# A change to a kernel

A Trainium2 kernel in Tile for eight cores. Each change is traced through the code before it is run; then its result is given, and at the end why.

## The inputs

From the reference program:

~~~python
kernel_name = 'mk_early_fusion_d1_tok_img768_r4_a8b857'
~~~

The reference program's inputs, by name, type and shape, before any split over the cores:

~~~text
x: bfloat16 [32, 224, 224, 3]
txt: bfloat16 [32, 77, 192]
L0_tok_W: bfloat16 [3840, 192]
L0_tok_b: bfloat16 [192]
L0_attn_ln_w: bfloat16 [192]
L0_attn_w_comp: bfloat16 [192, 128]
L0_attn_w_qkv: bfloat16 [128, 576]
L0_attn_w_reso: bfloat16 [128, 48]
L0_attn_qn_w: bfloat16 [16]
L0_attn_kn_w: bfloat16 [16]
L0_attn_w_outgate: bfloat16 [128, 192]
L0_attn_head_decay: bfloat16 [12]
L0_attn_temperature: bfloat16 [1]
L0_attn_w_proj: bfloat16 [192, 192]
L0_attn_memn_w: bfloat16 [192]
L0_attn_ffn_ln_w: bfloat16 [192]
L0_attn_w1: bfloat16 [192, 512]
L0_attn_w2: bfloat16 [192, 512]
L0_attn_w3: bfloat16 [512, 192]
L0_ffn_router_w: bfloat16 [8, 192]
L0_ffn_w1: bfloat16 [8, 192, 768]
L0_ffn_b1: bfloat16 [8, 768]
L0_ffn_w2: bfloat16 [8, 768, 192]
L0_ffn_b2: bfloat16 [8, 192]
~~~

## The kernel

This version passes the check below. Parts that the changes do not touch are left out, as marked.

~~~python
from contextlib import ExitStack, nullcontext
import numpy as np
import concourse.bass as bass
import concourse.tile as tile
from concourse import mybir
F32 = mybir.dt.float32
F16 = mybir.dt.float16
BF16 = mybir.dt.bfloat16
I32 = mybir.dt.int32
ALU = mybir.AluOpType
ACT = mybir.ActivationFunctionType
AX = mybir.AxisListType
ENG = mybir.EngineType
CORES = ("core_a", "core_b", "hbm")
BLOCKS = ((0, 1), (2, 3), (4, 5), (6, 7), (8,))
NB = len(BLOCKS)
ATTN_AT, ATTN_LEN = (0, 12, 35, 60, 85), (50, 60, 60, 60, 55)
MOE_AT, MOE_LEN = {0: 50, 1: 75, 4: 150}, {0: 30, 1: 30, 4: 15}
SPARSE = (2, 3)
SPARSE_AT, SPARSE_LEN = 122, 50
T0 = BLOCKS[SPARSE[0]][0]
NS = sum(len(BLOCKS[b]) for b in SPARSE)
NSLOT = (2 * 128 * NS - 8) // 128 + 8
ROW = 256
NCOL = 1152
def input_shard_spec():
    return {
        "x": (CORES, None, None, None),
        "txt": (CORES, None, None),
    }
def _constants():
    p = np.arange(128)
    ident = np.eye(128)
    causal = (p[:, None] <= p[None, :]).astype(np.float64)
    block = causal * ((p[:, None] // 32) == (p[None, :] // 32))
    km = np.zeros((128, 4, 17))
    km[p, p // 32, :] = (p % 32 < 16)[:, None]
    c16 = np.concatenate([ident, causal, block, km.reshape(128, -1)], axis=1).astype(np.float16)
    pos = np.stack([p, 128 + p, 256 + p % 32], 1)
    inv = 1.0 / 10000.0 ** (np.arange(0, 16, 2) / 16.0)
    fr = pos[:, :, None] * inv[None, None, :]
    cos = np.concatenate([np.cos(fr), np.cos(fr)], -1)
    sin = np.concatenate([-np.sin(fr), np.sin(fr)], -1)
    misc = -np.stack([(p % 16 < 8), (p % 16 >= 8)], 1).astype(np.float64)
    c32 = np.concatenate(
        [cos.reshape(128, -1), sin.reshape(128, -1), pos + 1.0, misc], axis=1
    ).astype(np.float32)
    return c16, c32
def kernel(tc: tile.TileContext, ins: dict, outs: list) -> None:
    nc = tc.nc
    out = outs[0]
    V, A, G, PE = nc.vector, nc.scalar, nc.gpsimd, nc.tensor
    c16_np, c32_np = _constants()
    c16_d = nc.inline_tensor(c16_np, name="c16_tab")
    c32_d = nc.inline_tensor(c32_np, name="c32_tab")
    def bc(ap, axis, n):
        ap = ap.unsqueeze(axis)
        shape = list(ap.shape)
        shape[axis] = n
        return ap.to_broadcast(shape)
    with (
        tc.sbuf_pool(name="const", bufs=1) as cp,
        tc.sbuf_pool(name="big", bufs=1) as bp,
        tc.tile_pool(name="dram", bufs=1, space=bass.MemoryType.DRAM) as dp_,
        tc.psum_pool(name="psa", bufs=3) as pa_pool,
        tc.psum_pool(name="psb", bufs=2) as pb_pool,
        tc.psum_pool(name="psd", bufs=1) as pd_pool,
        tc.psum_pool(name="psw", bufs=2) as pw_pool,
    ):
        def ps(dtype=F32, b=1):
            pool = pb_pool if b % 2 else pa_pool
            return pool.tile([128, 512 if dtype == F32 else 1024], dtype, name="ps_t", tag="ps")
        def ps2():
            return pw_pool.tile([128, 512], F32, name="pw_t", tag="pw")
        def psd():
            return pd_pool.tile([128, 512], F32, name="pd_t", tag="pd")
        stack = ExitStack()
        patch = ExitStack()
        xp_ = patch.enter_context(tc.sbuf_pool(name="patch", bufs=1))
        xs = xp_.tile([56, 2, 14, 384], BF16, name="xs")
        xv = ins["x"].rearrange("i (y t p) (g x) c -> (i y) t p g (x c)", y=14, t=2, g=14)
        xsv = xs[:].rearrange("q t g (p f) -> q t p g f", p=8)
        wraw = xp_.tile([128, 2, 15, 192], BF16, name="wraw")
        wv = ins["L0_tok_W"].rearrange("(t p k) d -> p t k d", t=2, p=128)
        txs = cp.tile([77, 4, 192], BF16, name="txs")
        c16 = cp.tile([128, c16_np.shape[1]], F16, name="c16")
        c32 = cp.tile([128, c32_np.shape[1]], F32, name="c32")
        wcb = cp.tile([96, 2, 128], BF16, name="wcb")
        wall = cp.tile([128, 816], BF16, name="wall")
        wpb = cp.tile([96, 2, 192], BF16, name="wpb")
        wfb = cp.tile([96, 2, 1024], BF16, name="wfb")
        w3b = cp.tile([128, 4, 192], BF16, name="w3b")
        rwb = cp.tile([8, 192], BF16, name="rwb")
        b2b = cp.tile([8, 192], BF16, name="b2b")
        m1a = bp.tile([128, 8, 768], BF16, name="m1a")
        m1b = bp.tile([128, 8, 768], BF16, name="m1b")
        m2 = bp.tile([128, 8, 6, 192], BF16, name="m2")
        nc.sync.dma_start(c16[:], c16_d[:])
        nc.scalar.dma_start(c32[:], c32_d[:])
        for p in range(8):
            (nc.sync, nc.scalar)[p % 2].dma_start(xsv[:, 0, p], xv[:, 0, p])
        nc.scalar.dma_start(wraw[:, 0], wv[:, 0])
        nc.scalar.dma_start(wraw[:, 1], wv[:, 1])
        for p in range(8):
            nc.sync.dma_start(xsv[:, 1, p], xv[:, 1, p])
# ... lines 106 to 126 left out
        causal = c16[:, 128:256]
        blockm = c16[:, 256:384]
        kvm = c16[:, 384:384 + 68]
        cosv = c32[:, 0:48].rearrange("p (s d) -> p s d", s=3)
        sinv = c32[:, 48:96].rearrange("p (s d) -> p s d", s=3)
        posv = c32[:, 96:99]
        nL, nR = (c32[:, 99 + j:100 + j] for j in range(2))
        def vec2(name, src):
            t = cp.tile([96, 2], BF16, name=name + "_b")
            nc.gpsimd.dma_start(t[:], src.rearrange("(m p) -> p m", p=96), allow_slow_non_contiguous=True)
            f = cp.tile([96, 2], F32, name=name)
            G.tensor_copy(f[:], t[:])
            return f
        tokb = vec2("tokb", ins["L0_tok_b"])
        lnw = vec2("lnw", ins["L0_attn_ln_w"])
        memw = vec2("memw", ins["L0_attn_memn_w"])
        ffw = vec2("ffw", ins["L0_attn_ffn_ln_w"])
        def bvec(name, src, n):
            t = cp.tile([128, n], BF16, name=name + "_b")
            nc.gpsimd.dma_start(t[:], src.partition_broadcast(128))
            f = cp.tile([128, n], F32, name=name)
            G.tensor_copy(f[:], t[:])
            return f
        qw = bvec("qw", ins["L0_attn_qn_w"][:], 16)
        kw = bvec("kw", ins["L0_attn_kn_w"][:], 16)
        hdec = bvec("hdec", ins["L0_attn_head_decay"][:], 12)
        temp = bvec("temp", ins["L0_attn_temperature"][:], 1)
        idb = cp.tile([128, 128], BF16, name="idb")
        V.tensor_copy(idb[:], id16)
        dummy = psd()
        def warm(rhs, n):
            with tc.high_priority(offset=-100000):
                for _ in range(n):
                    PE.matmul(dummy[:, 0:rhs.shape[-1]], lhsT=id16, rhs=rhs, start=True, stop=True)
        warm(c16[:, 0:452], 22)
        def rsqrt(y, x, n):
            xi = x.bitcast(I32)
            t = wk.tile([128, 72], I32, name="rs_t", tag="rs_t")
            y0 = wk.tile([128, 72], I32, name="rs_y", tag="rs_y")
            u = wk.tile([128, 72], F32, name="rs_u", tag="rs_u")
            V.tensor_scalar(t[:, :n], xi, 1, None, ALU.logical_shift_right)
            V.tensor_scalar(y0[:, :n], t[:, :n], -1.0, float(0x5F3759DF), ALU.mult, ALU.add)
            cur = y0[:, :n].bitcast(F32)
            for it in range(2):
                V.scalar_tensor_tensor(u[:, :n], cur, -0.5, x, ALU.mult, ALU.mult)
                V.tensor_tensor(u[:, :n], u[:, :n], cur, ALU.mult)
                nxt = y if it == 1 else cur
                V.scalar_tensor_tensor(nxt, u[:, :n], 1.5, cur, ALU.add, ALU.mult)
                cur = nxt
        w5 = wraw[:].rearrange("p t (k c) d -> p t k c d", k=5)
        fw, wL, wR, wG, cL, cR = (
            xp_.tile([128, 2, 3, 192], F16, name="w_" + n) for n in ("in", "l", "r", "g", "cl", "cr"))
        for t in range(2):
            W0, W1, W2, W3, W4 = (w5[:, t, k] for k in range(5))
            WP, WQ = (W1, W3) if t == 0 else (W2, W4)
            s12, s34, hp_ = (
                xp_.tile([128, 3, 192], F16, name="s%d" % n, tag="s%d" % n, bufs=2) for n in range(3))
            with tc.high_priority(offset=1000):
                G.tensor_tensor(hp_[:], W0, WP, ALU.add)
                G.tensor_tensor(wG[:, t], hp_[:], WQ, ALU.add)
            V.tensor_tensor(s12[:], W1, W2, ALU.add)
            V.tensor_tensor(s34[:], W3, W4, ALU.add)
            V.tensor_tensor(fw[:, t], W0, s12[:], ALU.add)
            V.tensor_tensor(fw[:, t], fw[:, t], s34[:], ALU.add)
            V.scalar_tensor_tensor(wL[:, t], s34[:], nL, fw[:, t], ALU.mult, ALU.add)
            V.scalar_tensor_tensor(wR[:, t], s12[:], nR, fw[:, t], ALU.mult, ALU.add)
            V.scalar_tensor_tensor(cL[:, t], WQ, nL, wG[:, t], ALU.mult, ALU.add)
            V.scalar_tensor_tensor(cR[:, t], WP, nR, wG[:, t], ALU.mult, ALU.add)
        xT = xp_.tile([128, 6, 14, 56], BF16, name="xT")
        for t in range(2):
            xg = xs[:, t].rearrange("q g (f c) -> q g c f", c=3)
            for c in range(3):
                pt = pw_pool.tile([128, 1024], BF16, name="pt", tag="pw")
                for g in range(14):
                    PE.transpose(pt[:, g * 56:(g + 1) * 56], xg[:, g, c], idb[0:56, 0:56])
                src = pt[:, 0:784].rearrange("p (g q) -> p g q", g=14)
                A.copy(xT[:, 3 * t + c], src)
                warm(xT[:, 3 * t + c].rearrange("p g q -> p (g q)")[:, 0:256], 6)
        hT = bp.tile([96, 2, NCOL], F16, name="hT")
        V.memset(hT[:, :, 1024:1152], 0.0)
        acc = {}
        for m in range(2):
            for hf in range(2):
                acc[m, hf] = ps(b=(2 * m + hf) // 3)
        started = set()
        def tmm(m, hf, oap, lhsT, rhs, last=False):
            st = (m, hf) not in started
            started.add((m, hf))
            PE.matmul(oap, lhsT=lhsT, rhs=rhs, start=st, stop=last, skip_group_check=True)
        for ck in range(6):
            t, c = divmod(ck, 3)
            gs = slice(1, 14) if t == 0 else slice(0, 13)
            ge = 0 if t == 0 else 13
            xv4 = xT[:, ck].rearrange("p g (i y) -> p g i y", y=14)
            last = ck == 5
            for m in range(2):
                ms = slice(96 * m, 96 * m + 96)
                a0_, a1_ = (acc[m, hf][0:96, 0:392].rearrange("p (g i y) -> p g i y", g=7, i=4) for hf in range(2))
                tmm(m, 0, a0_[:, 1:7, :, gs], fw[:, t, c, ms], xv4[:, 1:7, :, gs])
                tmm(m, 1, a1_[:, 0:6, :, gs], fw[:, t, c, ms], xv4[:, 7:13, :, gs])
                tmm(m, 0, a0_[:, 0, :, gs], wL[:, t, c, ms], xv4[:, 0, :, gs])
                tmm(m, 1, a1_[:, 6, :, gs], wR[:, t, c, ms], xv4[:, 13, :, gs])
                tmm(m, 0, a0_[:, 1:7, :, ge], wG[:, t, c, ms], xv4[:, 1:7, :, ge])
                tmm(m, 1, a1_[:, 0:6, :, ge], wG[:, t, c, ms], xv4[:, 7:13, :, ge])
                tmm(m, 0, a0_[:, 0, :, ge], cL[:, t, c, ms], xv4[:, 0, :, ge], last)
                tmm(m, 1, a1_[:, 6, :, ge], cR[:, t, c, ms], xv4[:, 13, :, ge], last)
        for m in range(2):
            hv = hT[:, m, 0:1024].rearrange("p (i t) -> p i t", i=4)[:, :, 0:196].rearrange(
                "p i (y g) -> p g i y", y=14)
            for hf in range(2):
                av = acc[m, hf][0:96, 0:392].rearrange("p (g i y) -> p g i y", g=7, i=4)
                ho = hv[:, 7 * hf:7 * hf + 7]
                if m == 0:
                    V.tensor_scalar(ho, av, tokb[:, m:m + 1], None, ALU.add)
                else:
                    A.activation(ho, av, ACT.Identity, bias=tokb[:, m:m + 1])
        tp = ps(BF16)
        tpv = tp[0:96, 0:640].rearrange("p (m i t) -> p m i t", m=2, i=4)
        for m in range(2):
# ... lines 246 to 251 left out
        wk = stack.enter_context(tc.sbuf_pool(name="work", bufs=2, reuse_waits="tile"))
        wqk = cp.tile([128, 384], BF16, name="wqk")
        G.tensor_copy(wqk[:].rearrange("p (s d h) -> p s h d", s=2, d=16),
                      wall[:, 0:384].rearrange("p (s h d) -> p s h d", s=2, h=12))
        wl = cp.tile([96, 2, 128], F16, name="wl")
        for m in range(2):
            V.tensor_scalar(wl[:, m], wcb[:, m], lnw[:, m:m + 1], 0.5, ALU.mult, ALU.mult)
        ones = cp.tile([96, 96], F16, name="ones")
        V.memset(ones[:], 1.0)
        pm = ps()
        for m in range(2):
            PE.matmul(pm[0:96, 0:128], lhsT=ones[:], rhs=wl[:, m], start=m == 0, stop=m == 1)
        wcc = cp.tile([96, 2, 128], F16, name="wcc")
        for m in range(2):
            V.scalar_tensor_tensor(wcc[:, m], pm[0:96, 0:128], -1.0 / 192.0, wl[:, m], ALU.mult, ALU.add)
        wp = cp.tile([96, 2, 192], F16, name="wp")
        wf = cp.tile([96, 2, 1024], F16, name="wf")
        for m in range(2):
            V.tensor_scalar(wp[:, m], wpb[:, m], memw[:, m:m + 1], 0.5, ALU.mult, ALU.mult)
            V.tensor_scalar(wf[:, m], wfb[:, m], ffw[:, m:m + 1], None, ALU.mult)
        rp = ps(BF16)
        PE.transpose(rp[:, 0:8], rwb[:, 0:128], idb[0:8, 0:8])
        PE.transpose(rp[0:64, 8:16], rwb[:, 128:192], idb[0:8, 0:8])
        rT = cp.tile([128, 2, 8], BF16, name="rT")
        V.tensor_copy(rT[:, 0], rp[:, 0:8])
        V.tensor_copy(rT[0:64, 1], rp[0:64, 8:16])
        ctab = cp.tile([128, 3, 2, 16, 12], F16, name="ctab")
        stab = cp.tile([128, 3, 2, 16, 12], F16, name="stab")
        for j, w in enumerate((qw, kw)):
            cw = cp.tile([128, 3, 16], F16, name="cw%d" % j)
            sw = cp.tile([128, 3, 16], F16, name="sw%d" % j)
# ... lines 283 to 287 left out
        dk = cp.tile([128, 12], F32, name="dk")
# ... lines 289 to 291 left out
        dtt = cp.tile([128, 12], F32, name="dtt")
        V.tensor_scalar(dtt[:], dk[:], -1.0, 1.0, ALU.mult, ALU.add)
        lnd = cp.tile([128, 12], F32, name="lnd")
        A.activation(lnd[:], dk[:], ACT.Ln)
        dtab = cp.tile([128, 3, 24], F32, name="dtab")
        for j in range(3):
            A.activation(dtab[:, j, 0:12], lnd[:], ACT.Exp, scale=posv[:, j:j + 1])
        dtmp = cp.tile([128, 3, 12], F32, name="dtmp")
# ... lines 300 to 302 left out
        dtb = cp.tile([128, 3, 24], BF16, name="dtb")
        V.tensor_copy(dtb[:], dtab[:])
        yTa = bp.tile([128, NCOL], F16, name="yTa")
        yTb = bp.tile([128, NCOL], F16, name="yTb")
        with tc.high_priority(offset=-1000):
            G.memset(yTb[64:128, :], 0.0)
            G.memset(yTb[64:65, :], 1.0)
        kv = bp.tile([128, 4, 2, 3, 68], BF16, name="kv")
        accs = bp.tile([128, 9, 192], F32, name="accs")
        wes = bp.tile([128, 9, 8], F32, name="wes")
        qd = bp.tile([128, 9, 24, 32], BF16, name="qd")
        vg = bp.tile([128, 9, 12, 17], F16, name="vg")
        with tc.high_priority(offset=-1000):
            G.memset(qd[:, :, :, 16:32], 0.0)
            G.memset(vg[:, :, :, 16:17], 1.0)
        res = bp.tile([128, 9, 192], BF16, name="res")
        yr = bp.tile([128, NS, ROW], F16, name="yr")
        ybuf = dp_.tile([NS * 128, ROW], F16, name="ybuf")
        obuf = dp_.tile([NSLOT * 128, 192], F32, name="obuf")
        hot = cp.tile([128, NS, 2, 8], F32, name="hot")
        rank = cp.tile([128, NS, 8], F32, name="rank")
        wk2 = cp.tile([128, NS, 2], F32, name="wk2")
        macc = cp.tile([128, NS + 1, 8], F16, name="macc")
        iti = cp.tile([128, 128], I32, name="iti")
        iota8 = cp.tile([128, 8], F32, name="iota8")
        iota128 = cp.tile([128, 128], F16, name="iota128")
        edge = cp.tile([128, NSLOT + 1], F32, name="edge")
        token = cp.tile([128, NS, 2], F32, name="token")
        slots = cp.tile([1, NSLOT], F32, name="slots")
        ones8 = cp.tile([128, 8], F32, name="ones8")
        ones128 = cp.tile([128, 128], F16, name="ones128")
        with tc.high_priority(offset=-2000):
# ... lines 335 to 341 left out
            iti2 = cp.tile([128, NS, 2], I32, name="iti2")
# ... lines 343 to 347 left out
        mhalf = cp.tile([128, 8], F32, name="mhalf")
        G.memset(mhalf[:], -0.5)
        def attn(b):
            ts = BLOCKS[b]
            TB = len(ts)
            i0 = ts[0]
            ib = slice(i0, i0 + TB)
            pb_ = slice(2, 3) if i0 == 8 else slice(0, 2)
            bcol = 128 * i0
            hx = wk.tile([128, TB, 192], F16, name="hx", tag="hx")
            hp = ps(F16, b)
            for j in range(TB):
                for m in range(2):
                    PE.transpose(hp[:, 192 * j + 96 * m:192 * j + 96 * m + 96],
                                 hT[:, m, bcol + 128 * j:bcol + 128 * j + 128], id16[0:96, 0:96])
            A.copy(hx[:].rearrange("p t d -> p (t d)"), hp[:, 0:192 * TB])
            zp = ps(b=b)
            for j in range(TB):
                for m in range(2):
                    PE.matmul(zp[:, 128 * j:128 * j + 128], lhsT=hT[:, m, bcol + 128 * j:bcol + 128 * j + 128],
                              rhs=wcc[:, m], start=m == 0, stop=m == 1, skip_group_check=True)
            st = wk.tile([128, TB, 2], F32, name="st", tag="st")
            for j in range(TB):
                s6 = wk.tile([128, 6], F32, name="s6", tag="s6", bufs=4)
                V.bn_stats(s6[:], hx[:, j])
                V.bn_aggr(st[:, j], s6[:])
            rx = wk.tile([128, 2, TB], F32, name="rx", tag="rx")
            rs = wk.tile([128, 2, TB], F32, name="rs", tag="rs")
            G.tensor_scalar(rx[:, 1], st[:, :, 1], 1.0 + 1e-6, 1e-11, ALU.mult, ALU.add)
            G.tensor_scalar(rx[:, 0], st[:, :, 1], 1e-5, None, ALU.add)
            G.tensor_tensor(rs[:], rx[:], mhalf[:, 0:2 * TB].rearrange("p (a t) -> p a t", a=2), ALU.pow)
            zh = wk.tile([128, TB, 128], F16, name="zh", tag="zh")
            V.tensor_tensor(zh[:], zp[:, 0:128 * TB].rearrange("p (t d) -> p t d", t=TB), bc(rs[:, 1], 2, 128), ALU.mult)
            tz = wk.tile([128, TB, 128], F16, name="tz", tag="tz")
            A.activation(tz[:], zh[:], ACT.Tanh)
            lat = wk.tile([128, TB, 128], F16, name="lat", tag="lat")
            V.scalar_tensor_tensor(lat[:], tz[:], 1.0, zh[:], ALU.add, ALU.mult)
            xa = wk.tile([128, TB, 192], F16, name="xa", tag="xa")
            for j in range(TB):
                G.tensor_scalar(xa[:, j], hx[:, j], st[:, j, 0:1], rs[:, 0, j:j + 1], ALU.subtract, ALU.mult)
            G.tensor_tensor(accs[:, ib], hx[:], xa[:], ALU.add)
            yield
            lp = ps(F16, b)
            for j in range(TB):
                PE.transpose(lp[:, 128 * j:128 * j + 128], lat[:, j], id16)
            latT = wk.tile([128, 128 * TB], F16, name="latT", tag="latT")
            A.copy(latT[:], lp[:, 0:128 * TB])
            qk = wk.tile([128, TB, 2, 16, 12], F16, name="qk", tag="qk", bufs=1)
            ssq = wk.tile([128, TB, 24], F32, name="ssq", tag="ssq")
            tg = wk.tile([128, TB, 240], F16, name="tg", tag="tg")
            sog = wk.tile([128, TB, 192], F16, name="sog", tag="sog")
            vt = wk.tile([128, TB, 192], F16, name="vt", tag="vt")
            for j in range(TB):
                lj = latT[:, 128 * j:128 * j + 128]
                q_ps = ps(b=b)
                PE.matmul(q_ps[:, 0:384], lhsT=lj, rhs=wqk[:], start=True, stop=True)
                sq = wk.tile([128, 2, 16, 12], F32, name="sq", tag="sq")
                A.activation(sq[:].rearrange("p s d h -> p (s d h)"), q_ps[:, 0:384], ACT.Square, scale=0.25)
                A.copy(qk[:, j].rearrange("p s d h -> p (s d h)"), q_ps[:, 0:384])
                V.tensor_reduce(ssq[:, j].rearrange("p (s h) -> p s h", s=2), sq[:].rearrange("p s d h -> p s h d"), AX.X,
                                ALU.add)
                v_ps = ps(b=b)
                PE.matmul(v_ps[:, 0:432], lhsT=lj, rhs=wall[:, 384:816], start=True, stop=True)
                A.activation(tg[:, j], v_ps[:, 192:432], ACT.Tanh, scale=0.5)
                A.copy(vt[:, j], v_ps[:, 0:192])
                V.scalar_tensor_tensor(sog[:, j], tg[:, j, 0:192], 1.0, v_ps[:, 192:384], ALU.add, ALU.mult)
                yield
            rq = wk.tile([128, TB * 24], F16, name="rq", tag="rq")
            V.tensor_scalar(ssq[:], ssq[:], 1e-6, None, ALU.add)
            rsqrt(rq[:], ssq[:].rearrange("p t h -> p (t h)"), 24 * TB)
            th = tg[:, :, 192:240].rearrange("p t (h c) -> p t h c", c=4)
            dph = wk.tile([128, TB, 12], F32, name="dph", tag="dph")
            a0 = wk.tile([128, TB, 12], F32, name="a0", tag="a0")
            a1 = wk.tile([128, TB, 12], F32, name="a1", tag="a1")
            gate = wk.tile([128, TB, 12], F32, name="gate", tag="gate")
            G.tensor_tensor(dph[:], th[:, :, :, 1], th[:, :, :, 3], ALU.subtract)
            G.tensor_scalar(a0[:], th[:, :, :, 0], 0.5, 0.5, ALU.mult, ALU.add)
            G.tensor_scalar(a1[:], th[:, :, :, 2], 0.5, 0.5, ALU.mult, ALU.add)
            G.tensor_tensor(a0[:], a0[:], a1[:], ALU.mult)
            qn = wk.tile([128, 2 * TB, 16, 12], F16, name="qn", tag="qn")
            q4 = qk[:].rearrange("p t s d h -> p (t s) d h")
            V.tensor_tensor(qn[:], q4, bc(rq[:].rearrange("p (s h) -> p s h", h=12), 2, 16), ALU.mult)
            t1 = wk.tile([128, 2 * TB, 16, 12], F16, name="t1", tag="t1")
            t2 = wk.tile([128, 2 * TB, 16, 12], F16, name="t2", tag="t2")
# ... lines 432 to 458 left out
            on = wk.tile([128, TB, 192], F16, name="on", tag="on")
            so = wk.tile([128, TB], F32, name="so", tag="so")
            yield
            for j, i in enumerate(ts):
                tq, tk = ps(BF16, b), ps(BF16, b)
                for c in range(3):
                    PE.transpose(tq[:, 128 * c:128 * c + 128], qd[:, i, 4 * c:4 * c + 4].rearrange("p h d -> p (h d)"),
# ... lines 466 to 468 left out
                qT = wk.tile([128, 3, 128], BF16, name="qT", tag="qT")
                kT = wk.tile([128, 3, 128], BF16, name="kT", tag="kT")
                A.copy(qT[:].rearrange("p c t -> p (c t)"), tq[:, 0:384])
                V.tensor_copy(kT[:].rearrange("p c t -> p (c t)"), tk[:, 0:384])
                S = wk.tile([128, 4, 3, 128], BF16, name="S", tag="S")
                mk = blockm if i == 8 else causal
                for r in range(4):
                    sp = ps(b=b)
                    rows = slice(32 * r, 32 * r + 32)
                    for c in range(3):
# ... lines 479 to 481 left out
                    if r % 2 == 0 or i == 8:
                        V.tensor_tensor(S[:, r], sv, bc(mk, 1, 3), ALU.mult)
                    else:
                        A.copy(S[:, r], sv)
                        G.affine_select(S[:, r], S[:, r], pattern=[[0, 3], [1, 128]], compare_op=ALU.is_ge, fill=0.0,
                                        base=0, channel_multiplier=-1)
                yield
                op = ps(b=b)
                first = True
                if i == 8:
# ... lines 492 to 506 left out
                if i < 8:
                    im, half = divmod(i, 2)
                    kp = ps(b=b)
                    srcs = [i] if half == 0 else [i - 1, i]
                    for n, s in enumerate(srcs):
                        for c in range(3):
# ... lines 513 to 519 left out
                den = wk.tile([128, 12], F32, name="den", tag="den")
# ... lines 521 to 523 left out
                junk = wk.tile([128, 192], F16, name="junk", tag="junk")
                A.activation(junk[:], on[:, j], ACT.Square, scale=float(192.0 ** -0.5), accum_out=so[:, j:j + 1])
                yield
            ro = wk.tile([128, TB], F32, name="ro", tag="ro")
            G.tensor_scalar(so[:], so[:], 1e-6, None, ALU.add)
            G.tensor_tensor(ro[:], so[:], mhalf[:, 0:TB], ALU.pow)
            ot = ps(F16, b)
            for j in range(TB):
                for m in range(2):
                    PE.transpose(ot[0:96, 128 * (TB * m + j):128 * (TB * m + j) + 128], on[:, j, 96 * m:96 * m + 96], id16)
            oT = wk.tile([96, 2, 128 * TB], F16, name="oT", tag="oT")
            A.copy(oT[:].rearrange("p m t -> p (m t)"), ot[0:96, 0:256 * TB])
            x1 = wk.tile([128, TB, 192], F32, name="x1", tag="x1", bufs=1)
            so2 = wk.tile([128, TB], F32, name="so2", tag="so2")
            for j, i in enumerate(ts):
                ap_ = ps(b=b)
                for m in range(2):
                    PE.matmul(ap_[:, 0:192], lhsT=oT[:, m, 128 * j:128 * j + 128], rhs=wp[:, m], start=m == 0, stop=m == 1)
                at = wk.tile([128, 192], F32, name="at", tag="at")
                V.scalar_tensor_tensor(at[:], ap_[:, 0:192], ro[:, j:j + 1], sog[:, j], ALU.mult, ALU.mult)
                V.tensor_tensor(x1[:, j], at[:], xa[:, j], ALU.add)
                G.tensor_tensor(accs[:, i], at[:], accs[:, i], ALU.add)
                junk2 = wk.tile([128, 192], F16, name="junk2", tag="junk")
                A.activation(junk2[:], x1[:, j], ACT.Square, scale=float(192.0 ** -0.5), accum_out=so2[:, j:j + 1])
            yield
            ro2 = wk.tile([128, TB], F32, name="ro2", tag="ro2")
            G.tensor_scalar(so2[:], so2[:], 1e-6, None, ALU.add)
            G.tensor_tensor(ro2[:], so2[:], mhalf[:, 0:TB], ALU.pow)
            xn = wk.tile([128, TB, 192], F16, name="xn", tag="xn")
            for j in range(TB):
                V.tensor_scalar(xn[:, j], x1[:, j], ro2[:, j:j + 1], None, ALU.mult)
            xt = ps(F16, b)
            for j in range(TB):
                for m in range(2):
                    PE.transpose(xt[0:96, 128 * (TB * m + j):128 * (TB * m + j) + 128], xn[:, j, 96 * m:96 * m + 96], id16)
            xnT = wk.tile([96, 2, 128 * TB], F16, name="xnT", tag="xnT")
# ... lines 560 to 562 left out
            gT = wk.tile([128, 4, nt], F16, name="gT", tag="gT", bufs=1)
            for fc in range(4):
                pa, pb = ps(b=b), ps(b=b)
                for m in range(2):
                    PE.matmul(pa[:, 0:nt], lhsT=wf[:, m, 128 * fc:128 * fc + 128], rhs=xnT[:, m],
# ... lines 568 to 571 left out
                sa = wk.tile([128, nt], F16, name="sa", tag="sa")
# ... lines 573 to 576 left out
            mv = wk.tile([128, TB, 2], F32, name="mv", tag="mv")
            for j, i in enumerate(ts):
                fp = ps(b=b)
                for fc in range(4):
                    PE.matmul(fp[:, 0:192], lhsT=gT[:, fc, 128 * j:128 * j + 128], rhs=w3b[:, fc],
                              start=fc == 0, stop=fc == 3)
                V.scalar_tensor_tensor(accs[:, i], fp[:, 0:192], 0.5, accs[:, i], ALU.mult, ALU.add)
                s6 = wk.tile([128, 6], F32, name="s6b", tag="s6", bufs=4)
# ... lines 585 to 587 left out
            rv = wk.tile([128, TB], F32, name="rv", tag="rv")
# ... lines 589 to 594 left out
            else:
                y = wk.tile([128, TB, 192], F16, name="y", tag="y")
# ... lines 597 to 600 left out
            bs = slice(bcol, bcol + nt)
            yp = ps(F16, b)
            for j in range(TB):
                PE.transpose(yp[:, 128 * j:128 * j + 128], y[:, j, 0:128], id16)
# ... lines 605 to 607 left out
            yield
            lg = ps(b=b)
            for j in range(TB):
                cs = slice(bcol + 128 * j, bcol + 128 * j + 128)
# ... lines 612 to 615 left out
            ls = wk.tile([128, TB, 8], F32, name="ls", tag="ls")
            mx = wk.tile([128, TB, 8], F32, name="mx", tag="mx")
# ... lines 618 to 621 left out
            if not sparse:
                nb = wk.tile([128, TB], F32, name="nb", tag="nb")
                tw = wk.tile([128, TB, 8], F32, name="tw", tag="tw")
# ... lines 625 to 627 left out
                ge = wk.tile([128, TB, 8], F32, name="ge", tag="ge")
# ... lines 629 to 631 left out
            else:
                ix = wk.tile([128, TB, 8], mybir.dt.uint32, name="ix", tag="ix")
                for j in range(TB):
                    V.max_index(ix[:, j], mx[:, j], ls[:, j])
                ixf = wk.tile([128, TB, 2], F32, name="ixf", tag="ixf")
# ... lines 637 to 639 left out
                both = wk.tile([128, TB, 8], F16, name="both", tag="both")
                V.tensor_tensor(both[:], hot[:, js, 0], hot[:, js, 1], ALU.add)
                rk = ps(b=b)
                for j in range(TB):
                    n = i0 - T0 + j
# ... lines 645 to 650 left out
                dm = wk.tile([128, TB, 1], F32, name="dm", tag="dm")
# ... lines 652 to 655 left out
                w2_ = wk.tile([128, TB, 8], F32, name="w2_", tag="w2_")
# ... lines 657 to 659 left out
            w16 = wk.tile([128, TB, 8], F16, name="w16", tag="w16")
            V.tensor_copy(w16[:], w8)
            wt = ps(F16, b)
            for j in range(TB):
                PE.transpose(wt[0:8, 128 * j:128 * j + 128], w16[:, j], id16)
            wT = wk.tile([8, nt], F16, name="wT", tag="wT")
            A.copy(wT[:], wt[0:8, 0:nt])
            for j, i in enumerate(ts):
                bpm = ps(b=b)
                PE.matmul(bpm[:, 0:192], lhsT=wT[:, 128 * j:128 * j + 128], rhs=b2b[:], start=True, stop=True)
                bw = wk.tile([128, 192], F32, name="bw", tag="at")
                A.copy(bw[:], bpm[:, 0:192])
                G.tensor_tensor(accs[:, i], bw[:], accs[:, i], ALU.add)
            yield
        def moe(b):
            ts = BLOCKS[b]
            nt = 128 * len(ts)
            bs = slice(128 * ts[0], 128 * ts[0] + nt)
            hh = {}
            def up(e, k):
                if k == 0:
                    hh[e] = wk.tile([128, 6, nt], BF16, name="hh", tag="hh")
                w = ps2()
                for s in range(2):
                    fs = slice(256 * k + 128 * s, 256 * k + 128 * s + 128)
                    wo = w[:, nt * s:nt * s + nt]
                    PE.matmul(wo, lhsT=m1a[:, e, fs], rhs=yTa[:, bs], start=True, stop=False, skip_group_check=True)
                    PE.matmul(wo, lhsT=m1b[:, e, fs], rhs=yTb[:, bs], start=False, stop=True, skip_group_check=True)
                A.activation(hh[e][:, 2 * k:2 * k + 2].rearrange("p s t -> p (s t)"), w[:, 0:2 * nt], ACT.Gelu)
            def down(e, j):
                i = ts[j]
                dp = psd()
                for f in range(6):
                    PE.matmul(dp[:, 0:192], lhsT=hh[e][:, f, 128 * j:128 * j + 128], rhs=m2[:, e, f],
                              start=f == 0, stop=f == 5)
                dst = accs[:, i] if e < 7 else res[:, i]
                V.scalar_tensor_tensor(dst, dp[:, 0:192], wes[:, i, e:e + 1], accs[:, i], ALU.mult, ALU.add)
            for k in range(3):
                up(0, k)
                yield
            for e in range(8):
                for k in range(3):
                    if e < 7:
                        up(e + 1, k)
                    if k < len(ts):
                        down(e, k)
                    yield
        def experts():
            cn = ps(b=1)
            PE.matmul(cn[:, 0:8], lhsT=ones128[:], rhs=macc[:, NS], start=True, stop=True)
            full = wk.tile([128, 8, NS], F32, name="full", tag="full", bufs=1)
            V.tensor_tensor(full[:], bc(cn[:, 0:8], 2, NS), bc(edge[:, 0:NS], 1, 8), ALU.is_gt)
            nt_ = wk.tile([128, 3, 8], F32, name="nt_", tag="nt_", bufs=1)
            V.tensor_reduce(nt_[:, 0], full[:], AX.X, ALU.add)
            V.tensor_tensor_scan(nt_[:, 1], ones8[:], nt_[:, 0], 0.0, ALU.mult, ALU.add)
            V.tensor_tensor(nt_[:, 2], nt_[:, 1], nt_[:, 0], ALU.subtract)
            V.tensor_scalar(nt_[:, 2], nt_[:, 2], 128.0, -1.0, ALU.mult, ALU.add)
            at_ = wk.tile([128, NS, 8], F32, name="at_", tag="at_", bufs=1)
            V.tensor_tensor(at_[:], rank[:], bc(nt_[:, 2], 1, NS), ALU.add)
            pick = wk.tile([128, NS, 2, 8], F32, name="pick", tag="pick", bufs=1)
            V.tensor_tensor(pick[:], hot[:], bc(at_[:], 2, 2), ALU.mult)
            row = wk.tile([128, NS * 2], F32, name="row", tag="row", bufs=1)
            V.tensor_reduce(row[:], pick[:].rearrange("p t k e -> p (t k) e"), AX.X, ALU.add)
            ge_ = wk.tile([128, 2 * NS, NSLOT + 1], F32, name="ge_", tag="ge_", bufs=1)
            V.tensor_tensor(ge_[:], bc(row[:], 2, NSLOT + 1), bc(edge[:], 1, 2 * NS), ALU.is_ge)
            hi = wk.tile([128, 2 * NS], F32, name="hi", tag="hi", bufs=1)
            V.tensor_reduce(hi[:], ge_[:, :, 1:NSLOT + 1], AX.X, ALU.add)
            lo = wk.tile([128, 2 * NS], F32, name="lo", tag="lo", bufs=1)
            V.scalar_tensor_tensor(lo[:], hi[:], -128.0, row[:], ALU.mult, ALU.add)
            G.tensor_tensor(ge_[:, :, 0:NSLOT], ge_[:, :, 0:NSLOT], ge_[:, :, 1:NSLOT + 1], ALU.subtract)
            tb = wk.tile([128, 2 * NS, NSLOT], F16, name="tb", tag="tb", bufs=1)
            G.tensor_tensor(tb[:], ge_[:, :, 0:NSLOT], bc(token[:].rearrange("p t k -> p (t k)"), 2, NSLOT), ALU.mult)
            tab = ps(b=1)
            for n in range(2 * NS):
                oh = wk.tile([128, 128], F16, name="oh", tag="oh", bufs=4)
                V.tensor_scalar(oh[:], iota128[:], lo[:, n:n + 1], None, ALU.is_equal)
                PE.matmul(tab[:, 0:NSLOT], lhsT=oh[:], rhs=tb[:, n], start=n == 0, stop=n == 2 * NS - 1)
            who = wk.tile([128, NSLOT], mybir.dt.uint32, name="who", tag="who", bufs=1)
            V.tensor_copy(who[:], tab[:, 0:NSLOT])
            past = wk.tile([1, NSLOT, 8], F32, name="past", tag="past", bufs=1)
            V.tensor_tensor(past[:], bc(slots[:], 2, 8), bc(nt_[0:1, 1], 1, NSLOT), ALU.is_ge)
            ex_ = wk.tile([1, NSLOT], F32, name="ex_", tag="ex_", bufs=1)
            V.tensor_reduce(ex_[:], past[:], AX.X, ALU.add)
            wi = wk.tile([1, NSLOT], I32, name="wi", tag="wi", bufs=1)
            V.tensor_scalar(wi[:], ex_[:], 7.0, None, ALU.min)
            rowi = wk.tile([128, NS * 2], mybir.dt.uint32, name="rowi", tag="rowi", bufs=1)
            V.tensor_copy(rowi[:], row[:])
            st_ = {}
            def load(s):
                yg = wk.tile([128, ROW], F16, name="yg", tag="yg", bufs=5)
                G.indirect_dma_start(yg[:], None, ybuf[:], bass.IndirectOffsetOnAxis(who[:, s:s + 1], 0))
                st_[s] = [yg]
            def up(s, hf):
                if hf == 0:
                    yg = st_[s][0]
                    tp_ = ps(F16, 1)
                    for m in range(2):
                        PE.transpose(tp_[:, 128 * m:128 * m + 128], yg[:, 128 * m:128 * m + 128], id16)
                    yt = wk.tile([128, 2, 128], F16, name="yt", tag="yt")
                    V.tensor_copy(yt[:].rearrange("p m t -> p (m t)"), tp_[:, 0:256])
                    h_ = wk.tile([128, 6, 128], BF16, name="hs", tag="hs")
                    e = nc.tensor.value_load(wi[0:1, s:s + 1], min_val=0, max_val=7)
                    st_[s] += [yt, h_, e]
                yg, yt, h_, e = st_[s]
                w = ps2()
                for c in range(3):
                    fs = slice(384 * hf + 128 * c, 384 * hf + 128 * c + 128)
                    wo = w[:, 128 * c:128 * c + 128]
                    for m, mt in enumerate((m1a, m1b)):
                        PE.matmul(wo, lhsT=mt[:, bass.ds(e, 1), fs].rearrange("p o f -> p (o f)"), rhs=yt[:, m],
                                  start=m == 0, stop=m == 1, skip_group_check=True)
                A.activation(h_[:, 3 * hf:3 * hf + 3].rearrange("p s t -> p (s t)"), w[:, 0:384], ACT.Gelu)
            def down(s):
                yg, yt, h_, e = st_.pop(s)
                dp = psd()
                for f in range(6):
                    PE.matmul(dp[:, 0:192], lhsT=h_[:, f],
                              rhs=m2[:, bass.ds(e, 1), f].rearrange("p o d -> p (o d)"), start=f == 0, stop=f == 5)
                og = wk.tile([128, 192], F32, name="og", tag="og", bufs=3)
                V.tensor_copy(og[:], dp[:, 0:192])
                nc.sync.dma_start(obuf[128 * s:128 * s + 128], og[:])
            for s in range(3):
                load(s)
            yield
            for s in range(NSLOT + 1):
                if s + 3 < NSLOT:
                    load(s + 3)
                for hf in range(2):
                    if s < NSLOT:
                        up(s, hf)
                    if hf == 0 and s > 0:
                        down(s - 1)
                    yield
            ob = wk.tile([128, NS, 2, 192], F32, name="ob", tag="ob", bufs=1)
            for j in range(NS):
                for k in range(2):
                    G.indirect_dma_start(ob[:, j, k], None, obuf[:],
                                         bass.IndirectOffsetOnAxis(rowi[:, 2 * j + k:2 * j + k + 1], 0))
            for j in range(NS):
                i = T0 + j
                V.scalar_tensor_tensor(ob[:, j, 0], ob[:, j, 0], wk2[:, j, 0:1], accs[:, i], ALU.mult, ALU.add)
                V.scalar_tensor_tensor(res[:, i], ob[:, j, 1], wk2[:, j, 1:2], ob[:, j, 0], ALU.mult, ALU.add)
            yield
        groups = [list(range(8))]
        ov = out.rearrange("(r i) t d -> t r i d", i=4)
        def finish(b):
            ts = BLOCKS[b]
            n = len(ts)
            ev = wk.tile([128, 8, n * 192], BF16, name="ev", tag="ev", bufs=1)
            with tc.collective(replica_groups=groups, shared_outs=[ev[:]], sems=1) as cc:
                (recv,) = cc.sems
                inc = cc.remote_dma_broadcast_einops(
# ... lines 812 to 814 left out
            for j, i in enumerate(ts):
                if i < 8:
                    im, half = divmod(i, 2)
                    nc.sync.dma_start(ov[128 * half:128 * half + 128, :, im], ev[:, :, 192 * j:192 * j + 192])
                else:
                    for im in range(4):
                        (nc.sync, nc.scalar)[im % 2].dma_start(ov[256:273, :, im], ev[32 * im:32 * im + 17, :, 192 * j:192 * j + 192])
        plan = []
        for b in range(NB):
            plan.append((ATTN_AT[b], 0, (), attn(b), ATTN_LEN[b] / 22.0, -b))
            if b not in SPARSE:
                plan.append((MOE_AT[b], 1, (b,), moe(b), MOE_LEN[b] / 27.0, 1))
        plan.append((SPARSE_AT, 1, SPARSE, experts(), SPARSE_LEN / (2.0 * NSLOT + 4), 1))
        while plan:
            plan.sort(key=lambda q: q[:3])
            t, kind, done, gen, dt, pr = plan.pop(0)
            with tc.high_priority(offset=2000) if pr == 0 else nullcontext():
                step = next(gen, "end")
            if step == "end":
# ... lines 834 to 839 left out
~~~

## The check

Each version is built for the chip and then run in the instruction-level simulator with its race detector on. The run must end, and the outputs must be finite and agree with the reference within bounds. A version can fail by a data race, a semaphore race, a deadlock, NaN or inf, wrong values, a read of memory that it has not written, or a refusal by the build. The simulator fills memory that was never written with NaN and refuses most reads of bytes that still belong to an earlier tile. Tile gives a tile its slot at its first write; tiles of one tag take their slots in the order in which the code first writes them, while other ready work may be reordered; a deadlock over slots is found when the kernel is built. The race detector takes semaphore waits and drains, with what follows from them, as order. Queue order serves between TensorE's matmuls and transposes, except in the row-tile case below; on another engine it does not order a compute instruction's write after an earlier compute instruction's read, whatever the distance. It also counts as data races, when nothing orders them, two engines on one PSUM bank and 32-partition quadrant, reads included; two matmuls from different row tiles of one tiling mode into one bank and quadrant; and two Pool instructions in which different Q7 cores both read or both write the same 16 partitions, the cores being counted from each operand's start partition. A wait on an engine's compute instruction covers its earlier compute instructions. Most reads of SBUF or PSUM bytes last written under another tensor's name are refused, padding included.

## Change 1, to the kernel above

~~~diff
--- before.py
+++ after.py
@@ -14,10 +14,10 @@
 CORES = ("core_a", "core_b", "hbm")
 BLOCKS = ((0, 1), (2, 3), (4, 5), (6, 7), (8,))
 NB = len(BLOCKS)
-ATTN_AT, ATTN_LEN = (0, 12, 35, 60, 85), (50, 60, 60, 60, 55)
-MOE_AT, MOE_LEN = {0: 50, 1: 75, 4: 150}, {0: 30, 1: 30, 4: 15}
+ATTN_AT, ATTN_LEN = (0, 20, 40, 60, 80), (60, 60, 60, 60, 55)
+MOE_AT, MOE_LEN = {0: 60, 1: 85, 4: 150}, {0: 40, 1: 40, 4: 15}
 SPARSE = (2, 3)
-SPARSE_AT, SPARSE_LEN = 122, 50
+SPARSE_AT, SPARSE_LEN = 122, 40
 T0 = BLOCKS[SPARSE[0]][0]
 NS = sum(len(BLOCKS[b]) for b in SPARSE)
 NSLOT = (2 * 128 * NS - 8) // 128 + 8
@@ -62,18 +62,16 @@
         tc.sbuf_pool(name="const", bufs=1) as cp,
         tc.sbuf_pool(name="big", bufs=1) as bp,
         tc.tile_pool(name="dram", bufs=1, space=bass.MemoryType.DRAM) as dp_,
-        tc.psum_pool(name="psa", bufs=3) as pa_pool,
+        tc.psum_pool(name="psa", bufs=2) as pa_pool,
         tc.psum_pool(name="psb", bufs=2) as pb_pool,
-        tc.psum_pool(name="psd", bufs=1) as pd_pool,
+        tc.psum_pool(name="psc", bufs=2) as pc_pool,
         tc.psum_pool(name="psw", bufs=2) as pw_pool,
     ):
         def ps(dtype=F32, b=1):
-            pool = pb_pool if b % 2 else pa_pool
+            pool = (pa_pool, pb_pool, pc_pool)[b % 3]
             return pool.tile([128, 512 if dtype == F32 else 1024], dtype, name="ps_t", tag="ps")
         def ps2():
             return pw_pool.tile([128, 512], F32, name="pw_t", tag="pw")
-        def psd():
-            return pd_pool.tile([128, 512], F32, name="pd_t", tag="pd")
         stack = ExitStack()
         patch = ExitStack()
         xp_ = patch.enter_context(tc.sbuf_pool(name="patch", bufs=1))
@@ -153,7 +151,7 @@
         temp = bvec("temp", ins["L0_attn_temperature"][:], 1)
         idb = cp.tile([128, 128], BF16, name="idb")
         V.tensor_copy(idb[:], id16)
-        dummy = psd()
+        dummy = ps(b=2)
         def warm(rhs, n):
             with tc.high_priority(offset=-100000):
                 for _ in range(n):
@@ -207,7 +205,7 @@
         acc = {}
         for m in range(2):
             for hf in range(2):
-                acc[m, hf] = ps(b=(2 * m + hf) // 3)
+                acc[m, hf] = ps(b=m)
         started = set()
         def tmm(m, hf, oap, lhsT, rhs, last=False):
             st = (m, hf) not in started
@@ -382,7 +380,7 @@
             A.activation(tz[:], zh[:], ACT.Tanh)
             lat = wk.tile([128, TB, 128], F16, name="lat", tag="lat")
             V.scalar_tensor_tensor(lat[:], tz[:], 1.0, zh[:], ALU.add, ALU.mult)
-            xa = wk.tile([128, TB, 192], F16, name="xa", tag="xa")
+            xa = wk.tile([128, TB, 192], F16, name="xa", tag="xa", bufs=3)
             for j in range(TB):
                 G.tensor_scalar(xa[:, j], hx[:, j], st[:, j, 0:1], rs[:, 0, j:j + 1], ALU.subtract, ALU.mult)
             G.tensor_tensor(accs[:, ib], hx[:], xa[:], ALU.add)
@@ -395,7 +393,7 @@
             qk = wk.tile([128, TB, 2, 16, 12], F16, name="qk", tag="qk", bufs=1)
             ssq = wk.tile([128, TB, 24], F32, name="ssq", tag="ssq")
             tg = wk.tile([128, TB, 240], F16, name="tg", tag="tg")
-            sog = wk.tile([128, TB, 192], F16, name="sog", tag="sog")
+            sog = wk.tile([128, TB, 192], F16, name="sog", tag="sog", bufs=3)
             vt = wk.tile([128, TB, 192], F16, name="vt", tag="vt")
             for j in range(TB):
                 lj = latT[:, 128 * j:128 * j + 128]
@@ -688,7 +686,7 @@
                 A.activation(hh[e][:, 2 * k:2 * k + 2].rearrange("p s t -> p (s t)"), w[:, 0:2 * nt], ACT.Gelu)
             def down(e, j):
                 i = ts[j]
-                dp = psd()
+                dp = ps2()
                 for f in range(6):
                     PE.matmul(dp[:, 0:192], lhsT=hh[e][:, f, 128 * j:128 * j + 128], rhs=m2[:, e, f],
                               start=f == 0, stop=f == 5)
@@ -705,7 +703,7 @@
                         down(e, k)
                     yield
         def experts():
-            cn = ps(b=1)
+            cn = ps(b=0)
             PE.matmul(cn[:, 0:8], lhsT=ones128[:], rhs=macc[:, NS], start=True, stop=True)
             full = wk.tile([128, 8, NS], F32, name="full", tag="full", bufs=1)
             V.tensor_tensor(full[:], bc(cn[:, 0:8], 2, NS), bc(edge[:, 0:NS], 1, 8), ALU.is_gt)
@@ -729,7 +727,7 @@
             G.tensor_tensor(ge_[:, :, 0:NSLOT], ge_[:, :, 0:NSLOT], ge_[:, :, 1:NSLOT + 1], ALU.subtract)
             tb = wk.tile([128, 2 * NS, NSLOT], F16, name="tb", tag="tb", bufs=1)
             G.tensor_tensor(tb[:], ge_[:, :, 0:NSLOT], bc(token[:].rearrange("p t k -> p (t k)"), 2, NSLOT), ALU.mult)
-            tab = ps(b=1)
+            tab = ps(b=0)
             for n in range(2 * NS):
                 oh = wk.tile([128, 128], F16, name="oh", tag="oh", bufs=4)
                 V.tensor_scalar(oh[:], iota128[:], lo[:, n:n + 1], None, ALU.is_equal)
@@ -752,7 +750,7 @@
             def up(s, hf):
                 if hf == 0:
                     yg = st_[s][0]
-                    tp_ = ps(F16, 1)
+                    tp_ = ps(F16, 0)
                     for m in range(2):
                         PE.transpose(tp_[:, 128 * m:128 * m + 128], yg[:, 128 * m:128 * m + 128], id16)
                     yt = wk.tile([128, 2, 128], F16, name="yt", tag="yt")
@@ -771,7 +769,7 @@
                 A.activation(h_[:, 3 * hf:3 * hf + 3].rearrange("p s t -> p (s t)"), w[:, 0:384], ACT.Gelu)
             def down(s):
                 yg, yt, h_, e = st_.pop(s)
-                dp = psd()
+                dp = ps(b=2)
                 for f in range(6):
                     PE.matmul(dp[:, 0:192], lhsT=h_[:, f],
                               rhs=m2[:, bass.ds(e, 1), f].rearrange("p o d -> p (o d)"), start=f == 0, stop=f == 5)
~~~

### Trace

1. The hunks, in order:
 - Schedule constants: ATTN_AT/ATTN_LEN become (0,20,40,60,80)/(60,60,60,60,55); MOE_AT becomes 60, 85, 150 and MOE_LEN 40, 40, 15; SPARSE_LEN becomes 40.
 - PSUM pools: psa 3→2, psd removed, psc added with 2; `ps` selects by `b % 3`; `psd()` is gone.
 - `dummy` moves to psc.
 - `acc` moves: m=0 to psa, m=1 to psb.
 - `xa` and `sog` go to bufs=3.
 - `dp` in moe's `down` moves to `ps2()`, tag "pw".
 - `cn`, `tab` and `tp_` in experts move to psa; `dp` in experts' `down` moves to psc.

2. PSUM space. Banks: 2+2+2+2 = 8, against 3+2+1+2 = 8 before. Each tile is 2 KiB per partition (512 fp32 or 1024 two-byte elements). The Trainium skill's PSUM page gives 8 banks of 2 KiB, so the sum fits exactly.

3. Patch phase. `acc[0,0]` and `acc[0,1]` take both psa slots; `acc[1,0]` and `acc[1,1]` take both psb slots. Next is `tp = ps(BF16)`, which has b=1 and so uses psb. Does it wait on something behind itself? It needs an `acc[1,*]` release, and that release is `A.activation(ho, av, ...)`, earlier in code and dependent on the matmuls. It closes. `dummy` holds one psc slot until the last `warm`; block 2's tiles can use the second slot meanwhile, and `warm` depends only on `c16` and xT.

4. Attention pools. Blocks 0 and 3 share psa, 1 and 4 psb, and 2 has psc to itself. Can one block run on two slots? Printed simultaneous pairs are `tq`/`tk`, `op`/`kp` and `pa`/`pb`. Blocks 1 and 3 already ran on psb with two. Block 4 formerly had three; its i == 8 branch is partly left out and is not judged. Its printed lines need no third tile.

5. Work tags in attention. The step is 60/22 = 2.73, so blocks 20 apart are 7.3 steps apart, against 12/2.27 = 5.3 for the closest pair before. `xa` and `sog` live longest, from the first steps to the x1 loop; with three slots the fourth block comes 22 steps after the first. `qk` and `x1`, with bufs=1, live only a few printed steps. No cycle appears in these lines. The growth is 768 B each for `xa` and `sog`, 1.5 KiB together; the total cannot be formed.

6. Starts against dependencies. attn(0) nominally ends at 60 and moe(0) starts at 60, kind 1 sorting after kind 0. attn(1) ends at 80, moe(1) starts at 85. attn(3) ends at 120, experts at 122. The margins resemble those before (50/50, 72/75, 120/122).

7. The moe hunk: `dp = ps2()` shares two "pw" slots with `w = ps2()` in `up`. Also shared between generators is tag "hh", with wk's default of two bufs: `hh[e] = wk.tile([128, 6, nt], BF16, name="hh", tag="hh")`. For a lone moe, `up(e+1,0)` needs hh[e-1], last read in `down(e-1,1)`, which precedes it in code. So one generator alone closes.

8. Do moe(0) and moe(1) now overlap? The step is 40/27 = 1.4815. moe(0) runs 60 to 100, moe(1) starts at 85. Steps 0-2 are `up(0,k)`; step 3+3e+k does `up(e+1,k)` and then `down(e,k)` for k < 2. The line re-queuing a generator is left out; the tuple's `dt` is taken as its increment. Order around 85:
 - 82.22 moe(0) step 15: up(5,0), down(4,0).
 - 83.70 step 16: up(5,1), down(4,1).
 - 85.00 moe(1) step 0: its up(0,0), called M0 below.
 - 85.19 moe(0) step 17: up(5,2).
 - 86.48 moe(1) step 1: up(0,1).
 - 86.67 moe(0) step 18: up(6,0), down(5,0).
 - 87.96 moe(1) step 2: up(0,2).
 - 88.15 moe(0) step 19: up(6,1), down(5,1).

9. Slots of "hh" on that order. At step 16 the holders are hh[4] and hh[5]. M0 is first written next and takes hh[4]'s slot once down(4,1) is through. The holders are now hh[5] and M0. hh[6] is next in tag order. It needs either hh[5], freed after down(5,0) and down(5,1), or M0, freed only after moe(1)'s down(0,1), much later. So the Gelu of up(6,0) cannot run before down(5,1), which comes after it in code. Can reordering rescue this? Ready matmuls of `down` may pass the blocked Gelu if their PSUM tile can be had.

10. Slots of "pw" on the same order. up(6,0) writes its `w` and keeps one slot, since the only reader, `A.activation(hh[e][:, 2 * k:2 * k + 2]...`, waits for hh[6]. down(5,0) takes the second slot; its `scalar_tensor_tensor` needs only `wes` and `accs`, so the slot returns. moe(1)'s up(0,2) takes it; its Gelu writes M0, which has a slot, so it returns again. Then up(6,1) takes it for its `w`; its Gelu also writes hh[6] and is blocked. Both "pw" slots are now held. down(5,1) follows with its `dp` in "pw"; tag order forbids it going before up(6,1)'s `w`. It waits for a "pw" slot, a "pw" slot waits for hh[6], hh[6] waits for hh[5], and hh[5] waits for down(5,1). The cycle is closed.

11. Check against the passing version. There the step was 30/27 = 1.111 and the offset 25/1.111 = 22.5 steps. M0 came after down(6,1) at step 22, and moe(1)'s second hh at 25.5 came after down(7,1) at step 25, so no hh allocation waited on later code. Its `dp` was also in psd, outside "pw". Both protections have gone together, which explains the difference.

12. Remaining hunks. `cn`, `tab` and `tp_` in psa are used one after another, when attn(0) and attn(3) are done. experts' `dp` in psc meets no attention block, attn(2) ending near 100. `finish` is partly left out and its printed lines are unchanged. These places show no fault.

13. Weighing: the ring of step 10 follows from tag order alone and no schedule avoids it, so the scheduler should run out of instructions it can place while the kernel is built. A missed space limit is only a remote alternative. The forecast is a slot deadlock between tags "hh" and "pw" where moe(0) and moe(1) overlap.

Verdict before the run: it deadlocks (chance of passing: 5 in 100).

### Result

The version deadlocked.

~~~text
concourse.bass_interp.DeadlockException: Deadlock detected!
Tile hh_2261 (needed by I-2267, InstActivation from kernel.py::686) is waiting for a slot of tag 'hh' (without tag= or offset=, a tile's tag is its name) of pool 'work' (bufs=2); all of that tag's slots are held by hh_2103, hh_2229.
Tile pw_t_2331 (needed by I-2332, InstMatmult from kernel.py::691) is waiting for a slot of tag 'pw' of pool 'psw' (bufs=2); all of that tag's slots are held by pw_t_2262, pw_t_2325.
Tile yt_3205 (needed by I-3206, InstTensorCopy from kernel.py::757) is waiting for a slot of tag 'yt' (without tag= or offset=, a tile's tag is its name) of pool 'work' (bufs=2); all of that tag's slots are held by yt_3118, yt_3160.
Tile ps_t_3292 (needed by I-3293, InstMatmult from kernel.py::755) is waiting for a slot of tag 'ps' of pool 'psa' (bufs=2); all of that tag's slots are held by ps_t_3202, ps_t_3247.
Tile yg_3378 (needed by I-3381, InstDMACopy from kernel.py::748) is waiting for a slot of tag 'yg' (without tag= or offset=, a tile's tag is its name) of pool 'work' (bufs=5); all of that tag's slots are held by yg_3153, yg_3198, yg_3243, yg_3288, yg_3333.
If the tiles on a line above must be live at the same time, raise bufs= for their tag or give some of them another tag.
Core 0, ins I-2333, InstMatmult from kernel.py::691 deadlocked waiting for instruction I-2332, InstMatmult from kernel.py::691 to start in instruction I-2333
Core 0, ins I-2334, InstMatmult from kernel.py::691 deadlocked waiting for instruction I-2333, InstMatmult from kernel.py::691 to start in instruction I-2334
Core 0, ins I-2338, InstTensorScalarPtr from kernel.py::694 deadlocked waiting for instruction I-2337, InstMatmult from kernel.py::691 to complete in instruction I-2338
Core 0, ins I-2393, InstMatmult from kernel.py::684 deadlocked waiting for instruction I-2332, InstMatmult from kernel.py::691 to start in instruction I-2393
[cut]
~~~

## Trying a fix

Steps 9 and 10 found it: hh_2261 is hh[6], blocked by hh_2103 (hh[5]) and hh_2229 (M0); pw_t_2262 and pw_t_2325 are the `w` tiles of up(6,0) and up(6,1), and pw_t_2331 is `dp` of down(5,1). Two overlapping generators need four "hh" slots.

~~~diff
--- before.py
+++ after.py
@@ -677,5 +677,5 @@
             def up(e, k):
                 if k == 0:
-                    hh[e] = wk.tile([128, 6, nt], BF16, name="hh", tag="hh")
+                    hh[e] = wk.tile([128, 6, nt], BF16, name="hh", tag="hh", bufs=4)
                 w = ps2()
                 for s in range(2):
~~~

When a generator asks for its next "hh", code still to come needs at most one of its own and two of the other's, so the fourth slot is obtainable. Each Gelu then returns its "pw" slot, and the "yt", "psa" and "yg" waits behind it clear. Two more slots of 3,072 B cost 6 KiB per partition; the printed tiles suggest it fits. A space refusal, or a fault in a left-out part, is the remaining risk. Chance of passing: 86 in 100.

The patched version passed the check.

The pass confirms that four "hh" slots cure the fault for the check; the patched version was not run on a chip. The change stays whole, at 6 KiB per partition. "Two overlapping generators need four" is too strong: four cover any interleaving, while on step 8's increments three would do, a size no run tested. `dp = ps2()` still shares "pw", and no run tested that hunk alone.

## Why change 1 failed

By Tile's rule the slots of one tag are taken in the order in which the code first writes them, and each is freed after its tile's last use, for "hh" and "pw" here the last reader. A generator that closes alone on two slots need not close when another generator's first writes come between its own. Before the change, the second generator's first "hh" came after the other's down(6,1), and `dp` had its own psd bank.

On a chip. The build stops while the instructions are being ordered, so no program exists and nothing reaches a chip.

The trace in hindsight. Steps 8 to 10 decided it, and the message bears them out: the run order around 85, then the slots. Step 8 rested on the left-out re-queue line, taking `dt` as the increment; the deadlock's holders agree with it. Step 4 left block 4's partly unprinted branch open, and step 5 the work-pool total; the patched version passes with the first unchanged and the second 6 KiB larger, which settles both for the check. Step 6 did not note that moe(1), ending at 85 + 26·1.48 = 123.5, overlaps experts from 122; the patched version passes with that overlap.

To carry over. When interleaved generators are re-timed or a tag that they share takes on more tiles, write out the merged order where they overlap and walk the slots of each shared tag, asking whether a tile waits for a reader that itself needs a slot held behind that tile.
